# A change to a kernel

A Trainium2 kernel in Tile. Each change is traced through the code before it is run; then its result is given, and at the end why.

## The inputs

From the reference program:

~~~python
kernel_name = 'mk_perceiver_d2_seqx_r4_c8f04e'
~~~

The reference program's inputs, by name, type and shape:

~~~text
x: float32 [2, 256, 256]
ctx_1024: float32 [2, 4096, 256]
mask_1x1xSxS2_ik0: int32 [1, 1, 256, 4096]
L0_attn_W_DQ: float32 [256, 32]
L0_attn_b_DQ: float32 [32]
L0_attn_W_UQ: float32 [32, 1024]
L0_attn_b_UQ: float32 [1024]
L0_attn_W_DKV: float32 [256, 32]
L0_attn_b_DKV: float32 [32]
L0_attn_W_UK: float32 [32, 1024]
L0_attn_b_UK: float32 [1024]
L0_attn_W_UV: float32 [32, 1024]
L0_attn_b_UV: float32 [1024]
L0_attn_W_QR: float32 [32, 256]
L0_attn_b_QR: float32 [256]
L0_attn_W_KR: float32 [256, 32]
L0_attn_b_KR: float32 [32]
L0_attn_W_O: float32 [1024, 256]
L0_attn_b_O: float32 [256]
L0_ffn_gate_w: float32 [8, 256]
L0_ffn_we_gate: float32 [8, 256, 688]
L0_ffn_we_up: float32 [8, 256, 688]
L0_ffn_we_down: float32 [8, 688, 256]
L0_ffn_sw_gate: float32 [256, 688]
L0_ffn_sw_up: float32 [256, 688]
L0_ffn_sw_down: float32 [688, 256]
L1_xattn_w_out: float32 [256, 256]
L1_xattn_b_out: float32 [256]
L1_attn_Wq: float32 [256, 256]
L1_attn_bq: float32 [256]
L1_attn_Wk: float32 [256, 256]
L1_attn_bk: float32 [256]
L1_attn_Wv: float32 [256, 256]
L1_attn_bv: float32 [256]
L1_ffn_sim_matrix: float32 [256, 16]
L1_ffn_gates: float32 [16]
L1_ffn_q_proj: float32 [16, 256, 64]
L1_ffn_k_proj: float32 [16, 256, 64]
L1_ffn_v_proj: float32 [16, 256, 64]
L1_ffn_o_proj: float32 [16, 64, 256]
~~~

## The kernel

This version passes the check below. Parts that the changes do not touch are left out, as marked.

~~~python
import math
from contextlib import ExitStack
import concourse.bass as bass
import concourse.tile as tile
from concourse import mybir
from concourse.masks import make_identity
from concourse._compat import with_exitstack
F32 = mybir.dt.float32
BF16 = mybir.dt.bfloat16
I32 = mybir.dt.int32
AF = mybir.ActivationFunctionType
ALU = mybir.AluOpType
AX = mybir.AxisListType
PSUM = bass.MemoryType.PSUM
P = 128
B, S, D = 2, 256, 256
NT = 4
S2 = 4096
NKC = S2 // P
NEG = -1e20
@with_exitstack
def tile_perceiver(ctx: ExitStack, tc: tile.TileContext, t):
    nc = tc.nc
    def pool(es, name, bufs, space=None):
        kw = {} if space is None else {"space": space}
        return es.enter_context(tc.tile_pool(name=name, bufs=bufs, **kw))
# ... lines 27 to 30 left out
    def evac(out, in_):
        turn[0] ^= 1
        if turn[0]:
            nc.vector.tensor_copy(out, in_)
        else:
            nc.scalar.copy(out, in_)
    def bcast(ap, n):
        return ap.unsqueeze(len(ap.shape)).to_broadcast(list(ap.shape) + [n])
    x = cst.tile([P, NT, D], F32, name="x")
    xn = cst.tile([P, NT, D], F32, name="xn")
    xnT = cst.tile([P, 2, NT * P], F32, name="xnT")
    nc.sync.dma_start(x, t["x"].rearrange("b (q p) d -> p (b q) d", p=P))
    V = big.tile([P, B * NKC, 16 * 17 + 16], F32, name="V")
# ... lines 44 to 47 left out
    ident = cst.tile([P, P], F32, name="ident")
    make_identity(nc, ident)
    identb = cst.tile([P, P], BF16, name="identb")
    nc.vector.tensor_copy(identb, ident)
    eps = cst.tile([P, 1], F32, name="eps")
    nc.gpsimd.memset(eps, 1e-5)
    ones = cst.tile([P, P], F32, name="ones")
    nc.gpsimd.memset(ones, 1.0)
    upper = cst.tile([P, P], F32, name="upper")
# ... lines 57 to 60 left out
    falling = cst.tile([P, 16], F32, name="falling")
    nc.gpsimd.iota(falling, pattern=[[-1, 16]], base=16, channel_multiplier=0, allow_small_or_imprecise_dtypes=True)
    stack = cst.tile([P, 32], F32, name="stack")
    for g in range(4):
        nc.gpsimd.tensor_copy(stack[32 * g : 32 * g + 32, :], ident[32 * g : 32 * g + 32, 32 * g : 32 * g + 32])
    mvc = cst.tile([P, NT, 2], F32, name="mvc")
    mvd = cst.tile([P, NT, 2], F32, name="mvd")
    gw = cst.tile([P, 2, 8], F32, name="gw")
    ready = cst.tile([P, 1], F32, name="ready")
    def get_ready(func):
        tc.keep_in_program_order(nc.scalar.activation(ready, eps, func))
    def layernorm_stats(mv, sm, tt):
        st = sm.tile([P, 6], F32, name="st", bufs=2)
        nc.vector.bn_stats(st, x[:, tt, :])
        nc.vector.bn_aggr(mv[:, tt, :], st)
    def layernorm_T(es, tag, scale_rows=None, mv=None, then=None, between=None, turn=None):
        sm = pool(es, f"ln_{tag}", 1)
        pt, name = turn or (pool(es, f"lnp_{tag}", 2, PSUM), "ps_t")
        if mv is None:
            mv = sm.tile([P, NT, 2], F32, name="mv")
            for tt in range(NT):
                layernorm_stats(mv, sm, tt)
        rstd = sm.tile([P, NT], F32, name="rstd")
# ... lines 84 to 101 left out
    def transpose_tokens(pt, dst, src, name="ps_t"):
        for k in range(2):
            ps = pt.tile([P, NT * P], F32, name=name)
            for tt in range(NT):
                nc.tensor.transpose(
                    ps[:, tt * P : (tt + 1) * P], src[:, tt, k * P : (k + 1) * P], ident
                )
            evac(dst[:, k, :], ps)
    def chosen_two(sm, vals, n, tag, far):
        rank = falling[:, 0:n].unsqueeze(1).to_broadcast([P, NT, n])
        top = sm.tile([P, NT], F32, name=f"top{tag}")
        both = sm.tile([P, 2, NT, n], F32, name=f"sel{tag}")
        sel = [both[:, i] for i in range(2)]
        rest = sm.tile([P, NT, n], F32, name=f"rest{tag}")
        for i, v in enumerate((vals, rest)):
            s = sel[i]
            nc.vector.reduce_max(top, v, axis=AX.X)
            nc.vector.tensor_tensor(s, v, bcast(top, n), ALU.is_equal)
            nc.vector.tensor_tensor(s, s, rank, ALU.mult)
            nc.vector.reduce_max(top, s, axis=AX.X)
            nc.vector.tensor_tensor(s, s, bcast(top, n), ALU.is_equal)
            if i == 0:
                nc.vector.scalar_tensor_tensor(rest, s, -far, vals, op0=ALU.mult, op1=ALU.add)
        return both
    maskN = big.tile([P, 2, S2], BF16, name="maskN")
    maskA = big.tile([P, 8, S], BF16, name="maskA")
    maskM = big.tile([P, 24, S], I32, name="maskM")
    anyq = big.tile([P, 2], F32, name="anyq")
    anyb = big.tile([P, S], BF16, name="anyb")
    def step_tiles(s):
        return (2 - 2 * (s % 2), 3 - 2 * (s % 2)), s // 2
    added_tiles = sorted(step_tiles(s)[0][0] * 8 + 2 * step_tiles(s)[1] for s in (1, 3, 5, 7))
    by_vector = [step_tiles(6)[0][0] * 8 + 2 * step_tiles(6)[1]]
    ADDED = {kt: 2 * n for n, kt in enumerate(added_tiles)}
    KEPT = {kt: 2 * n for n, kt in enumerate(k for k in range(0, NKC, 2) if k not in ADDED)}
    TILES, ALWAYS = 15, 9
    dr = pool(ctx, "dram", 1, bass.MemoryType.DRAM)
    xnd = dr.tile([NT * P, D], F32, name="xnd")
    eod = dr.tile([TILES * P, D], F32, name="eod")
    onesd = dr.tile([8, P], F32, name="onesd")
    zerosd = dr.tile([4, 64], F32, name="zerosd")
    maxd = dr.tile([32, S], F32, name="maxd")
    nc.scalar.dma_start(onesd, ones[0:8, :])
    pad = cst.tile([P, 2, 32], F32, name="pad")
    nc.vector.memset(pad, 0.0)
    nc.scalar.dma_start(zerosd, pad[0:4].rearrange("p a b -> p (a b)"))
    mla = ExitStack()
    wm = pool(mla, "mla_w", 1)
    with ExitStack() as es:
# ... lines 151 to 153 left out
        FB = 1024
        def load_ctx(e, fb):
            ct = ctp.tile([P, 2, FB], F32, name="ct")
# ... lines 157 to 160 left out
            cn = ctp.tile([P, FB // P, D], F32, name="cn")
# ... lines 162 to 173 left out
        pa = pool(es, "pacc", 2, PSUM)
        w1 = wm.tile([P, 2, 2, 97], F32, name="w1")
        nc.vector.memset(w1, 0.0)
        b1 = wm.tile([97, 2], F32, name="b1")
        nc.vector.memset(b1, 0.0)
        for j, at, n in ((0, 0, "DQ"), (0, 64, "DQ"), (1, 0, "DKV"), (1, 64, "KR")):
# ... lines 180 to 186 left out
        wO = wt.tile([P, 8, D], F32, name="wO")
        nc.gpsimd.dma_start(wO, t["L0_attn_W_O"].rearrange("(h p) c -> p h c", p=P))
        wup = wt.tile([33, 3, 1024], F32, name="wup")
# ... lines 190 to 192 left out
        wqr = wt.tile([33, 256], F32, name="wqr")
        nc.gpsimd.dma_start(wqr[0:32, :], t["L0_attn_W_QR"])
        nc.gpsimd.dma_start(wqr[32:33, :], t["L0_attn_b_QR"].unsqueeze(0))
        up = wt.tile([P, 3, 8, 64], F32, name="up")
# ... lines 197 to 201 left out
        M = wm.tile([96, 8, 64], F32, name="M")
        nc.vector.memset(M, 0.0)
        N4 = wm.tile([P, 2, D], F32, name="N4")
        bO = wm.tile([P, D], F32, name="bO")
        nc.gpsimd.dma_start(bO, t["L0_attn_b_O"].partition_broadcast(P))
        with nc.allow_non_contiguous_dma(reason="small"):
            nc.gpsimd.dma_start(gw, t["gate_wT"].rearrange("(k p) e -> p k e", p=P))
        def factor(j):
            pv = pp.tile([P, 2, D], F32, name="ph").rearrange("p a b -> p (a b)").rearrange("p (h c) -> p h c", c=64)
            for h in range(8):
                nc.tensor.transpose(pv[:, h, 0:33], wup[:, j, h * P : (h + 1) * P], ident[0:33, 0:33])
            nc.scalar.copy(up[:, j, :, 0:33], pv[:, :, 0:33])
        def mla_weights():
            for j in range(1, 3):
                factor(j)
            pm = pp.tile([P, 2, D], F32, name="ph")
# ... lines 218 to 229 left out
            pn = pp.tile([P, 2, D], F32, name="ph")
# ... lines 231 to 237 left out
        def mla_bias():
            pb = pp.tile([P, 2, D], F32, name="ph")
# ... lines 240 to 245 left out
            rows = ctp.tile([P, 2, FB], F32, name="ct")[:, 0, 0:D]
            nc.scalar.copy(rows, pb[:, 0, :])
            pb = pp.tile([P, 2, D], F32, name="ph")
            nc.tensor.matmul(pb[:, 0, :], lhsT=ones, rhs=rows, start=True, stop=True)
            nc.vector.tensor_add(bO, pb[:, 0, :], bO)
        anyp = mp.tile([P, 2, 8], F32, name="anyp")
        def mask_part(i, pp):
            if i < 16:
                qb, c = i // 8, i % 8
                mi = mp.tile([P, 512], I32, name="mi", bufs=2)
                nc.scalar.dma_start(mi, t["mask"][0, 0, qb * P : (qb + 1) * P, c * 512 : (c + 1) * 512])
                dst = maskN[:, qb, c * 512 : (c + 1) * 512]
                nc.vector.tensor_scalar(dst, mi, 0.0, NEG, op0=ALU.is_equal, op1=ALU.mult)
                nc.vector.reduce_max(anyp[:, qb, c : c + 1], dst, axis=AX.X)
            elif i == 16:
                nc.vector.reduce_max(anyq, anyp, axis=AX.X)
                nc.vector.tensor_scalar(anyq, anyq, NEG / 2, None, op0=ALU.is_gt)
                rows = mp.tile([P, 2, P], F32, name="anyrows")
                nc.vector.tensor_copy(rows, bcast(anyq, P))
                pq = pp.tile([P, 2, D], F32, name="ph")
# ... lines 266 to 271 left out
            else:
                kt = 2 * (i - 17)
                mi = mp.tile([P, 512], I32, name="mi", bufs=2)
                v = mi.rearrange("p (n q) -> p n q", q=S)
                nc.scalar.dma_start(v, t["maskT"][kt * P : (kt + 2) * P, :].rearrange("(n p) q -> p n q", p=P))
                rows = anyb.unsqueeze(1).to_broadcast([P, 2, S])
                if kt in ADDED:
                    dst = maskA[:, ADDED[kt] : ADDED[kt] + 2, :]
                    nc.vector.scalar_tensor_tensor(dst, v, 0.0, rows, op0=ALU.is_equal, op1=ALU.mult)
                    nc.vector.tensor_scalar(dst, dst, NEG, None, op0=ALU.mult)
                else:
                    dst = maskM[:, KEPT[kt] : KEPT[kt] + 2, :]
                    nc.vector.scalar_tensor_tensor(dst, v, 0.0, rows, op0=ALU.is_equal, op1=ALU.mult)
                    nc.vector.tensor_scalar(dst, dst, -1.0, 1.0, op0=ALU.mult, op1=ALU.add)
        def columns(s):
            return 17 + min(16, max(0, (3 * (s - 20) + 1) // 2))
        pairs = [(e, fc) for e in range(B) for fc in range(0, NKC, 2)]
        acc = {}
        def second(e, fc, g, cn):
# ... lines 291 to 304 left out
        for e, fc in pairs:
# ... lines 306 to 310 left out
            if fc == 0:
                acc[e] = [pa.tile([P, D], F32, name=f"acc{qb}") for qb in range(2)]
            ct, cn = cts[(e, fb)]
            ph = pp.tile([P, 2, D], F32, name="ph")
# ... lines 315 to 321 left out
            g = gp.tile([P, 2, D], F32, name="g")
# ... lines 323 to 335 left out
    with ExitStack() as es:
# ... lines 337 to 342 left out
        scale = 1.0 / math.sqrt(128 + 32)
        cq = wk.tile([P, NT * P], F32, name="cq")
        ck_ = wk.tile([P, NT * P], F32, name="ck_")
        nc.gpsimd.memset(cq[96:128, :], 0.0)
        for j, (dst, m) in enumerate(((ck_, 96), (cq, 97))):
            jj = 1 - j
            pc = p_sc.tile([P, 512], F32, name="sc")
# ... lines 350 to 354 left out
        ckv = wk.tile([P, NT, 32], F32, name="ckv")
        G = wk.tile([P, 4, NT * P], F32, name="G")
        def keys_of(p):
            pg = p_sc.tile([P, 512], F32, name="sc")
            for j in range(2):
                nc.tensor.matmul(
                    pg[64 * j : 64 * j + 64, :], lhsT=M[:, 2 * p + j, :], rhs=ck_[0:96, :], start=True, stop=True
                )
            nc.vector.tensor_scalar_mul(G[:, p, :], pg, scale)
        def tokens_of_latents():
            pk = p_j.tile([P, D], F32, name="pj")[:, 0:P].rearrange("p (n c) -> p n c", c=32)
            for tt in range(NT):
                nc.tensor.transpose(pk[:, tt, :], ck_[0:32, tt * P : (tt + 1) * P], ident[0:32, 0:32])
            nc.vector.tensor_copy(ckv, pk)
        def scores(b, p):
            scs = [p_sc.tile([P, 2, S], F32, name="sc") for _ in range(2)]
# ... lines 371 to 378 left out
            for j in range(2):
                sc = scs[j]
                mx = wk2.tile([P, 2], F32, name="mx", bufs=4)
                nc.vector.tensor_reduce(mx, sc, axis=AX.X, op=ALU.max, negate=True)
                pr = wk2.tile([P, 2, S], F32, name="pr", bufs=6)
                den = wk2.tile([P, 2], F32, name="den", bufs=4)
# ... lines 385 to 393 left out
        uT = wk.tile([P, B, 2, S], F32, name="uT")
        def turned_probs(prs):
            prTs = []
            for j in range(2):
                pT = p_t.tile([P, 2, S], F32, name="pT")
# ... lines 399 to 403 left out
                prT = wk2.tile([P, 2, S], F32, name="prT", bufs=8)
# ... lines 405 to 407 left out
        def values(b, grp, prTs):
            pu = p_u.tile([P, S], F32, name="pu")
            for kb in range(2):
                for j in (3, 0, 1, 2):
                    nc.tensor.matmul(
                        pu[32 * j : 32 * j + 32, :], lhsT=ckv[:, 2 * b + kb, :], rhs=prTs[j][:, kb, :],
                        start=(kb == 0), stop=(kb == 1),
                    )
            nc.vector.tensor_copy(uT[:, b, grp, :], pu)
        def project_out(b):
            for qb in range(2):
                tt = b * 2 + qb
                px = p_j.tile([P, D], F32, name="pj")
                for grp in range(2):
                    nc.tensor.matmul(
                        px, lhsT=uT[:, b, grp, qb * P : (qb + 1) * P], rhs=N4[:, grp, :],
                        start=(grp == 0), stop=(grp == 1),
                    )
                nc.vector.tensor_add(x[:, tt, :], px, x[:, tt, :])
                layernorm_stats(mvc, wk, tt)
# ... lines 428 to 432 left out
        def finish_pair(b, p, prs):
            prTs, turned = turned_probs(prs)
            four.extend(prTs)
            if p % 2:
                with tc.issue_after(turned.ins):
                    values(b, p // 2, four)
                four.clear()
                if p == 3:
                    project_out(b)
# ... lines 442 to 454 left out
    with ExitStack() as es:
        wp = pool(es, "moe_w", 2)
        DF = 688
        NC6 = 6
        size = [P] * 5 + [DF - 5 * P]
        def load_expert(e, into=None):
# ... lines 461 to 466 left out
            wg, wu, wd = into or (
                wp.tile([P, 2, DF], F32, name="wg"), wp.tile([P, 2, DF], F32, name="wu"),
                wp.tile([P, NC6, D], F32, name="wd"),
# ... lines 470 to 479 left out
        sm = pool(es, "moe_s", 1)
# ... lines 481 to 483 left out
        steps = sm.tile([P, 4], F32, name="steps")
        nc.gpsimd.iota(steps, pattern=[[P, 4]], base=0, channel_multiplier=0, allow_small_or_imprecise_dtypes=True)
        place = sm.tile([P, P], F32, name="place")
        nc.gpsimd.iota(place, pattern=[[1, P]], base=1, channel_multiplier=0, allow_small_or_imprecise_dtypes=True)
        tiles = sm.tile([P, TILES], F32, name="tiles")
        nc.gpsimd.iota(tiles, pattern=[[1, TILES]], base=0, channel_multiplier=0, allow_small_or_imprecise_dtypes=True)
        token = sm.tile([P, NT], F32, name="token")
        nc.gpsimd.iota(token, pattern=[[P, NT]], base=0, channel_multiplier=1, allow_small_or_imprecise_dtypes=True)
        upto = sm.tile([P, 8, 8], F32, name="upto")
# ... lines 493 to 496 left out
        def token_tile(tt):
            return [xnT[:, k, tt * P : (tt + 1) * P] for k in range(2)]
        def up(xT, w):
            wg, wu, _ = w
            ga = ps.tile([P, 512], F32, name="ga")
            gb = ps.tile([P, 512], F32, name="gb")
            ua = ps.tile([P, 512], F32, name="ua")
# ... lines 504 to 506 left out
            h = hp.tile([P, DF], F32, name="h")
# ... lines 508 to 513 left out
        def turned(h):
            pT = ps.tile([P, 8, P], F32, name="pT")
            for c in range(NC6):
                m = size[c]
                nc.tensor.transpose(pT[0:m, c, :], h[:, c * P : c * P + m], ident)
            hT = hp.tile([P, NC6, P], F32, name="hT")
            nc.scalar.copy(hT[:, 0:4, :], pT[:, 0:4, :])
            nc.vector.tensor_copy(hT[:, 4, :], pT[:, 4, :])
            turned_last[0] = nc.vector.tensor_copy(hT[0 : size[5], 5, :], pT[0 : size[5], 5, :])
            return hT
        def down(hT, w):
            py = ps.tile([P, D], F32, name="py")
            for c in range(NC6):
                m = size[c]
                nc.tensor.matmul(py, lhsT=hT[0:m, c, :], rhs=w[2][0:m, c, :], start=(c == 0), stop=(c == NC6 - 1))
            return py
        def gathered(j, xg=None):
            xg = hp.tile([P, D], F32, name="xg") if xg is None else xg
            nc.gpsimd.indirect_dma_start(
                out=xg, out_offset=None, in_=xnd,
                in_offset=bass.IndirectOffsetOnAxis(ap=slot_token[:, j : j + 1], axis=0),
            )
            return xg
        def slot_tile(xg):
            px = ps2.tile([P, D], F32, name="px")
            for k in range(2):
                nc.tensor.transpose(px[:, k * P : (k + 1) * P], xg[:, k * P : (k + 1) * P], ident)
            xT = hp.tile([P, 2, P], F32, name="xT")
            nc.vector.tensor_copy(xT, px.rearrange("p (k q) -> p k q", k=2))
            return [xT[:, k, :] for k in range(2)]
        def keep(j, py):
            eo = hp.tile([P, D], F32, name="eo")
            nc.scalar.copy(eo, py)
            nc.scalar.dma_start(eod[j * P : (j + 1) * P, :], eo)
        def add_shared(tt, py):
            nc.vector.tensor_add(x[:, tt, :], py, x[:, tt, :])
        pl = ps2.tile([P, D], F32, name="px")[:, 0 : NT * 8].rearrange("p (n e) -> p n e", e=8)
# ... lines 551 to 556 left out
        prob = sm.tile([P, NT, 8], F32, name="prob")
        red = sm.tile([P, NT], F32, name="red")
# ... lines 559 to 564 left out
        two = chosen_two(sm, prob, 8, "moe", 4.0)
        chosen = sm.tile([P, NT, 8], F32, name="chosen")
# ... lines 567 to 569 left out
        pc = ps2.tile([P, D], F32, name="px")[:, 0:64].rearrange("p (a n e) -> p a n e", a=2, e=8)
# ... lines 571 to 573 left out
        before = sm.tile([P, NT + 1, 8], F32, name="before")
# ... lines 575 to 577 left out
        more = sm.tile([P, 8, 4], F32, name="more")
# ... lines 579 to 581 left out
        count = sm.tile([P, 8], F32, name="count")
        nc.vector.reduce_sum(count, more, axis=AX.X)
        sums = sm.tile([P, 8, 8], F32, name="sums")
        nc.vector.tensor_tensor(sums, upto, count.unsqueeze(1).to_broadcast([P, 8, 8]), ALU.mult)
        end = sm.tile([P, 8], F32, name="end")
        nc.vector.reduce_sum(end, sums, axis=AX.X)
        past = sm.tile([1, TILES, 8], F32, name="past")
# ... lines 589 to 591 left out
        which = sm.tile([1, TILES + 1], F32, name="which")
# ... lines 593 to 595 left out
        whichi = sm.tile([1, TILES + 1], I32, name="whichi")
        nc.vector.tensor_copy(whichi, which)
        rank = sm.tile([P, NT, 8], F32, name="rank")
        nc.vector.tensor_add(rank, pc[:, 1], before[:, 0:NT, :])
        part = sm.tile([P, 2, NT, 8], F32, name="part")
        nc.vector.tensor_tensor(part, two, rank.unsqueeze(1).to_broadcast([P, 2, NT, 8]), ALU.mult)
        rk = sm.tile([P, 2, NT], F32, name="rk")
# ... lines 603 to 607 left out
        tl = sm.tile([P, 2, NT], F32, name="tl")
        nc.vector.reduce_sum(tl, part, axis=AX.X)
        over = sm.tile([P, 2, NT, 3], F32, name="over")
# ... lines 611 to 613 left out
        dv = sm.tile([P, 2, NT], F32, name="dv")
# ... lines 615 to 617 left out
        inplace = sm.tile([P, 2, NT, P], F32, name="inplace")
        intile = sm.tile([P, 2, NT, TILES], F32, name="intile")
# ... lines 620 to 628 left out
        pt = ps2.tile([P, D], F32, name="px")[:, 0:TILES]
# ... lines 630 to 635 left out
        slot_token = sm.tile([P, TILES], I32, name="slot_token")
        nc.vector.tensor_copy(slot_token, pt)
        nc.vector.scalar_tensor_tensor(tl, tl, float(P), rk, op0=ALU.mult, op1=ALU.add)
        slot = sm.tile([P, 2, NT], I32, name="slot")
        nc.vector.tensor_scalar_add(slot, tl, -1.0)
        def expert_of(j):
            return nc.values_load(
                whichi[0:1, j : j + 1], engines=[mybir.EngineType.SP], min_val=0, max_val=7,
                skip_runtime_bounds_check_because="a sum of eight comparisons, at most seven by the minimum",
            )
# ... lines 646 to 656 left out
        def rest(j):
            with tc.If(n_tiles > j):
                load_expert(expert_of(j), shared)
                xg = hp.tile([P, D], F32, name="xgr", bufs=1)
                xT = slot_tile(gathered(j, xg))
                keep(j, down(turned(up(xT, shared)), shared))
                if j + 1 < TILES:
                    rest(j + 1)
# ... lines 665 to 671 left out
        G = {}
        for n, u in enumerate(work):
# ... lines 674 to 702 left out
            if u == ("e", 3):
                nc.vector.tensor_tensor(part, two, prob.unsqueeze(1).to_broadcast([P, 2, NT, 8]), ALU.mult)
                cw = sm.tile([P, 2, NT], F32, name="cw")
# ... lines 706 to 710 left out
            if u == ("e", ALWAYS - 1):
                for tt in range(NT):
                    for i in range(2):
                        G[tt, i] = hp.tile([P, D], F32, name="G", bufs=8)
# ... lines 715 to 719 left out
    wh = last.enter_context(tc.tile_pool(name="ha_w", bufs=1, side="right"))
    wq = wh.tile([P, 3, 2, D], F32, name="wq")
    bq = wh.tile([P, 3, 2], F32, name="bq")
    dft = wh.tile([P, 2, D], F32, name="dft")
    gates = wh.tile([P, 16], F32, name="gates")
    sig = wh.tile([P, 16], F32, name="sig")
    with ExitStack() as es:
        kp = pool(es, "xk", 1)
        sm = pool(es, "xa", 2)
        wk = pool(es, "xa1", 1)
        UNITS = [(b, h) for b in range(B) for h in range(16)]
        KEYS = 5
        kbuf = []
        for i in range(KEYS):
            kbuf.append(kp.tile([P, 1024], F32, name=f"keys{i}"))
        def load_keys(u):
            if u >= len(UNITS):
                return
            b, h = UNITS[u]
            for g in range(4):
                nc.sync.dma_start(
                    kbuf[u % KEYS][32 * g : 32 * g + 16, :],
                    t["ctxT"][b, 16 * h : 16 * h + 16, g * 1024 : (g + 1) * 1024],
                )
        def set_ones(i, queues):
            for g in range(4):
                queues[g % len(queues)].dma_start(
                    kbuf[i][32 * g + 16 : 32 * g + 32, :],
                    onesd.rearrange("a b -> (a b)").unsqueeze(0).to_broadcast([16, 1024]),
                )
# ... lines 750 to 752 left out
        wo = wk.tile([P, 2, D], F32, name="wo")
        nc.sync.dma_start(wo, t["w_outT"].rearrange("(k p) c -> p k c", p=P))
        bo = wk.tile([P, D], F32, name="bo")
        nc.gpsimd.dma_start(bo, t["L1_xattn_b_out"].partition_broadcast(P))
        QN = 5
        q0 = wk.tile([P, QN, S], F32, name="q0")
        with ExitStack() as es1:
            rooted = layernorm_T(es1, "d", scale_rows=anyq, mv=mvd, then=AF.Exp)
        def load_queries(u, queues):
# ... lines 762 to 765 left out
            for g in range(4):
                queues[g % len(queues)].dma_start(
                    q0[32 * g : 32 * g + 16, u % QN, :], xnT[p0 : p0 + 16, h // 8, b * S : (b + 1) * S]
                )
            if u >= QN:
                queues[0].dma_start(
                    q0[16:P:32, u % QN, :], zerosd.rearrange("a b -> (a b)").unsqueeze(0).to_broadcast([4, S])
                )
        with tc.issue_after(rooted.ins):
            nc.scalar.mul(q0[:, 1:, :], ones[:, 0:1].unsqueeze(2).to_broadcast([P, QN - 1, S]), 0.0)
        load_queries(1, (nc.sync, nc.scalar))
        for i in range(2, KEYS):
            set_ones(i, (nc.gpsimd,))
        for j, n in enumerate("qkv"):
            nc.sync.dma_start(wq[:, j], t[f"W{n}T"].rearrange("(k p) e -> p k e", p=P))
            with nc.allow_non_contiguous_dma(reason="biases by channel"):
                nc.sync.dma_start(bq[:, j, :], t[f"L1_attn_b{n}"].rearrange("(k p) -> p k", p=P))
        nc.sync.dma_start(dft, t["dft"].rearrange("(k p) e -> p k e", p=P))
        nc.sync.dma_start(gates, t["L1_ffn_gates"].partition_broadcast(P))
        p_s = pool(es, "xa_s", 2, PSUM)
        p_e = pool(es, "xa_e", 3, PSUM)
        p_a = pool(es, "xa_a", 1, PSUM)
        pa = p_a.tile([P, S], F32, name="pav")
        ao = xn
        LEAD = 12
        mxs = {}
        nc.vector.tensor_copy(pad[:, :, 0:16], xn[:, 0:2, 0:16])
        pt = p_e.tile([P, 512], F32, name="pe")[:, 0:S]
        for qb in range(2):
            for g in range(4):
# ... lines 796 to 798 left out
                )
        nc.vector.tensor_copy(q0[:, 0, :], pt)
        def max_mms(i):
            u, s = divmod(i, 8)
            b, h = UNITS[u]
            qb, c, gp = s // 4, (s // 2) % 2, s % 2
            if s == 3:
                load_keys(u + 2)
                load_queries(u + 2, (nc.sync,))
            if s == 0:
                mxs[u] = sm.tile([P, 2, 4], F32, name="mx", bufs=3)
            pm = p_s.tile([P, 2, 512], F32, name="pm")
            for j in range(2):
                g = 2 * gp + j
                nc.tensor.matmul(
                    pm[:, j, :], lhsT=q0[32 * g : 32 * g + 32, u % QN, qb * P : (qb + 1) * P],
                    rhs=kbuf[u % KEYS][32 * g : 32 * g + 32, c * 512 : (c + 1) * 512], start=True, stop=True,
                )
            junk = sm.tile([P, 2, 512], F32, name="junk", bufs=1)
            view = maskN[:, qb, :].rearrange("p (g c k) -> p g c k", g=4, c=2)[:, 2 * gp : 2 * gp + 2, c, :]
            nc.vector.tensor_tensor_reduce(
                out=junk, in0=pm, in1=view, scale=1.0, scalar=-3.0e38, op0=ALU.add, op1=ALU.max,
                accum_out=mxs[u][:, qb, s % 4 : s % 4 + 1],
            )
        def reduce_max_of(u):
            last_max = nc.vector.tensor_reduce(mneg[:, :, 0], mxs.pop(u), axis=AX.X, op=ALU.max, negate=True)
            rows = sm.tile([P, 2, 32], F32, name="mrows")
            nc.vector.transpose(rows.rearrange("p t i -> p (t i)"), mneg.rearrange("p t i -> p (t i)"))
            nc.sync.dma_start(maxd[u].rearrange("(t n i) -> n t i", t=2, n=4), rows[0:P:32])
            nc.sync.dma_start(q0[16:P:32, u % QN, :], maxd[u].unsqueeze(0).to_broadcast([4, S]))
            return last_max
        mneg = wk.tile([P, 2, 32], F32, name="mneg")
        nc.vector.memset(mneg, 0.0)
        av4 = wk.tile([P, 4, S], F32, name="av4")
        def finish(u):
            nc.scalar.copy(av4[:, u % 4, :], pa)
        def combine_four(u):
            pt = p_e.tile([P, 512], F32, name="pe")[:, 0:S]
            for n in range(4):
                nc.tensor.matmul(pt[32 * n : 32 * n + 32, :], lhsT=stack, rhs=av4[:, n, :], start=True, stop=True)
            avs = sm.tile([P, S], F32, name="avs")
            nc.scalar.copy(avs, pt)
            return avs
        def divide_four(u, avs):
            b, h = UNITS[u - 3]
            pt = p_e.tile([P, 512], F32, name="pe")[:, 0:S]
            for qb in range(2):
                nc.tensor.transpose(pt[:, qb * P : (qb + 1) * P], avs[:, qb * P : (qb + 1) * P], ident)
            ptv = pt.rearrange("p (t n w) -> p t n w", t=2, n=4)
            den = sm.tile([P, 2, 4], F32, name="den4")
            nc.vector.reciprocal(den, ptv[:, :, :, 16])
            return nc.vector.tensor_tensor(
                ao[:, 2 * b : 2 * b + 2, 16 * h : 16 * h + 64].rearrange("p t (n w) -> p t n w", w=16),
                ptv[:, :, :, 0:16], bcast(den, 16), ALU.mult,
            )
        def combine(u):
            b, h = UNITS[u]
            av = av4[:, u % 4, :]
            pt = p_e.tile([P, 512], F32, name="pe")
# ... lines 858 to 862 left out
            den = sm.tile([P, 2], F32, name="den")
            nc.vector.reciprocal(den, ptv[:, :, 16:17].rearrange("p t w -> p (t w)"))
            return nc.vector.tensor_tensor(
                ao[:, 2 * b : 2 * b + 2, 16 * h : 16 * h + 16], ptv[:, :, 0:16], bcast(den, 16), ALU.mult
            )
        held = []
        later = []
        done = summed = divided = None
        n_steps = 8 * len(UNITS)
        for T in range(-LEAD, n_steps + 4):
            i = T + LEAD
            tiles = []
            if 0 <= T < n_steps:
                u, s = divmod(T, 8)
                b, h = UNITS[u]
                gs, tp = step_tiles(s)
                for g in gs:
                    pe = p_e.tile([P, 512], F32, name="pe")
                    kt = g * 8 + 2 * tp
                    added = kt in ADDED
                    if added:
                        nc.tensor.matmul(
                            pe, lhsT=identb, rhs=maskA[:, ADDED[kt] : ADDED[kt] + 2, :].rearrange("p j q -> p (j q)"),
                            start=True, stop=False,
                        )
                    tiles.append((g, kt, pe, added))
            if i < n_steps:
                max_mms(i)
            for kt, e in later:
                mul = nc.vector.scalar_tensor_tensor(
                    e, e, 3.0e38, maskM[:, KEPT[kt] : KEPT[kt] + 2, :], op0=ALU.min, op1=ALU.mult
                )
                if divided is not None:
                    tc.add_manual_dep(
                        mul.ins, divided.ins.name,
                        mybir.DependencyInfo(mybir.DependencyClass.NoSync, mybir.DependencyReason.DATA),
                        reason="order",
                    )
            later = []
            if tiles:
                for j in range(2):
                    for g, kt, pe, added in tiles:
                        k0 = (2 * tp + j) * P
                        nc.tensor.matmul(
                            pe[:, j * S : (j + 1) * S], lhsT=kbuf[u % KEYS][32 * g : 32 * g + 32, k0 : k0 + P],
                            rhs=q0[32 * g : 32 * g + 32, u % QN, :], start=not added, stop=(j == 1 or not added),
                        )
                now = []
                for g, kt, pe, added in tiles:
                    e = sm.tile([P, 2, S], F32, name="e", bufs=10)
                    nc.scalar.activation(e.rearrange("p j q -> p (j q)"), pe, AF.Exp, scale=1.0 / 16.0)
                    if not added:
                        if kt in by_vector or (i >= n_steps and g == gs[0]):
                            later.append((kt, e))
                        else:
                            ei = e.bitcast(I32)
                            nc.gpsimd.tensor_tensor(ei, ei, maskM[:, KEPT[kt] : KEPT[kt] + 2, :], ALU.mult)
                    now.append((kt, e))
                if T == n_steps - 1:
                    tc.keep_in_program_order(nc.scalar.activation(sig, gates, AF.Exp, scale=-1.0))
                    nc.vector.tensor_scalar_add(sig, sig, 1.0)
                    nc.vector.reciprocal(sig, sig)
                    get_ready(AF.Sqrt)
            if summed is not None:
                divided = divide_four(*summed)
                summed = None
            if done is not None and done >= len(UNITS) - 4:
                divided = combine(done)
            elif done is not None and done % 4 == 3:
                summed = (done, combine_four(done))
            done = None
            if len(held) == 3 or (held and not tiles):
                hu, hs, ht = held.pop(0)
                hb, hh = UNITS[hu]
                for j in range(2):
                    for m, (kt, e) in enumerate(ht):
                        n = 2 * j + m
                        nc.tensor.matmul(
                            pa[32 * n : 32 * n + 32, :], lhsT=V[:, hb * NKC + kt + j, 17 * hh : 17 * hh + 32],
# ... lines 942 to 946 left out
            if tiles:
                held.append((u, s, now))
            if i % 8 == 7 and i < n_steps:
                last_max = reduce_max_of(i // 8)
                if i == 7:
                    with tc.issue_after(last_max.ins):
                        for tt in range(NT):
                            nc.vector.tensor_add(x[:, tt, :], x[:, tt, :], bo)
        wqe = wh.tile([P, 3, 2, D], F32, name="wqe")
        wqf = wqe.rearrange("p j m d -> p (j m d)")
        for n0 in (0, 8):
            pm = p_s.tile([P, 2, 512], F32, name="pm")
            pmf = pm.rearrange("p a b -> p (a b)")
            n1 = min(12, n0 + 8)
            for n in range(n0, n1):
# ... lines 962 to 969 left out
        for tt in range(NT):
            po = p_e.tile([P, D], F32, name="pe")
# ... lines 972 to 978 left out
    mvf = wl.tile([P, NT, 2], F32, name="mvf")
    WD = wl.tile([P, 3, 2, D], F32, name="WD")
    bD = wl.tile([P, 3, D], F32, name="bD")
    nc.gpsimd.memset(bD, 0.0)
    with ExitStack() as es:
        p_w = pool(es, "ha_w", 3, PSUM)
        for j in (1, 2, 0):
            pw = p_w.tile([P, 512], F32, name="pw")
# ... lines 987 to 993 left out
        for j in (1, 2, 0):
            pw = p_w.tile([P, 512], F32, name="pw")
# ... lines 996 to 1000 left out
    with ExitStack() as es:
        wk = pool(es, "ha", 1)
        wk2 = pool(es, "ha2", 2)
        idft = wk.tile([P, 2, D], F32, name="idft")
        nc.sync.dma_start(idft, t["idft"].rearrange("(k p) e -> p k e", p=P))
        sim = wl.tile([P, 2, 16], F32, name="sim")
        with nc.allow_non_contiguous_dma(reason="small"):
            nc.sync.dma_start(sim, t["L1_ffn_sim_matrix"].rearrange("(k p) e -> p k e", p=P))
        proj = wl.tile([P, 3, 2, 1024], F32, name="proj")
# ... lines 1010 to 1015 left out
        oproj = wl.tile([P, 8, D], F32, name="oproj")
# ... lines 1017 to 1021 left out
        NR = D // 2 + 1
        def spectrum(j, b):
            pf = ps.tile([P, 2, D], F32, name="pf")
            for tb in range(2):
                tt = 2 * b + tb
                for k in range(2):
                    nc.tensor.matmul(
                        pf[:, tb, :], lhsT=xnT[:, k, tt * P : (tt + 1) * P], rhs=WD[:, j, k, :],
                        start=(k == 0), stop=False,
                    )
                nc.tensor.matmul(pf[:, tb, :], lhsT=ones, rhs=bD[:, j, :], start=False, stop=True)
            return pf
        def magnitudes(eng, sq, tag):
            n = sq.shape[1]
            eng.tensor_tensor(sq[:, :, 1 : NR - 1], sq[:, :, 1 : NR - 1], sq[:, :, NR:D], ALU.add)
            mag = wk2.tile([P, n, NR], F32, name=f"mag{tag}")
            nc.scalar.activation(mag, sq[:, :, 0:NR], AF.Sqrt)
            return mag
        def product_real(out, tmp, a, b_, conj):
            nc.vector.tensor_mul(out[:, :, 0:NR], a[:, :, 0:NR], b_[:, :, 0:NR])
            nc.vector.tensor_mul(tmp, a[:, :, NR:D], b_[:, :, NR:D])
            orr = out[:, :, 1 : NR - 1]
            nc.vector.tensor_tensor(orr, orr, tmp, ALU.add if conj else ALU.subtract)
        def product_imag(out, tmp, a, b_, conj):
            oi = out[:, :, NR:D]
            nc.vector.tensor_mul(oi, a[:, :, NR:D], b_[:, :, 1 : NR - 1])
            nc.vector.tensor_mul(tmp, a[:, :, 1 : NR - 1], b_[:, :, NR:D])
            nc.vector.tensor_tensor(oi, oi, tmp, ALU.subtract if conj else ALU.add)
        xks = {}
        def keys_values(b, fk, fv):
            eng = nc.gpsimd if b else nc.vector
            ks = wk2.tile([P, 2, D], F32, name="ks")
            nc.scalar.copy(ks, fk)
            sq = wk2.tile([P, 4, D], F32, name="sqkv")
            nc.scalar.activation(sq[:, 0:2, :], fk, AF.Square)
            nc.scalar.activation(sq[:, 2:4, :], fv, AF.Square)
            xk = wk2.tile([P, 2, D], F32, name="xk")
            tmp = wk2.tile([P, 2, NR - 2], F32, name="tmp")
            product_real(xk, tmp, fv, ks, False)
            mag = magnitudes(eng, sq, "kv")
            tmp = wk2.tile([P, 2, NR - 2], F32, name="tmp")
# ... lines 1063 to 1070 left out
        def query_magnitudes(fq):
            sq = wk2.tile([P, 2, D], F32, name="sqq")
            nc.scalar.activation(sq, fq, AF.Square)
            mag = magnitudes(nc.gpsimd, sq, "q")
            nc.gpsimd.tensor_scalar_add(mag, mag, 1e-8)
            return mag
        def query_units(fq, mag):
            qn = wk2.tile([P, 2, D], F32, name="qn")
            nc.vector.reciprocal(mag, mag)
            nc.vector.tensor_mul(qn[:, :, 0:NR], fq[:, :, 0:NR], mag)
            nc.vector.tensor_mul(qn[:, :, NR:D], fq[:, :, NR:D], mag[:, :, 1 : NR - 1])
            return qn
        def running_sum(b):
            pc = ps2.tile([P, 2, D], F32, name="pc")
            nc.tensor.matmul(pc[:, 0, :], lhsT=upper, rhs=xks[b][:, 0, :], start=True, stop=True)
            nc.tensor.matmul(pc[:, 1, :], lhsT=ones, rhs=xks[b][:, 0, :], start=True, stop=False)
            nc.tensor.matmul(pc[:, 1, :], lhsT=upper, rhs=xks[b][:, 1, :], start=False, stop=True)
            return pc
        def back(b, pc, qn):
            z = wk2.tile([P, 2, D], F32, name="z")
            tmp = wk2.tile([P, 2, NR - 2], F32, name="tmp")
            product_real(z, tmp, pc, qn, True)
            tmp = wk2.tile([P, 2, NR - 2], F32, name="tmp")
            product_imag(z, tmp, pc, qn, True)
            pt = ps.tile([P, 2, S], F32, name="pf")
# ... lines 1096 to 1098 left out
            zT = wk2.tile([P, 2, S], F32, name="zT")
            nc.scalar.copy(zT, pt)
            po = ps.tile([P, 2, D], F32, name="pf")
# ... lines 1102 to 1121 left out
        sims = wl.tile([P, 2, 16], F32, name="sims")
# ... lines 1123 to 1126 left out
        pg = ps.tile([P, 2, D], F32, name="pf")
        for k in range(2):
            nc.tensor.matmul(pg[:, 0, 0:16], lhsT=ones, rhs=sims[:, k, :], start=(k == 0), stop=(k == 1))
        rs = wl.tile([P, 16], F32, name="rs")
# ... lines 1131 to 1135 left out
    with ExitStack() as es:
# ... lines 1137 to 1141 left out
        pa = pool(es, "me_a", 4, PSUM)
        E = 16
        sq = wk2.tile([P, D], F32, name="sq2")
        rn = wk.tile([P, NT], F32, name="rn")
# ... lines 1146 to 1148 left out
        early = wk.tile([P, 1], F32, name="early")
# ... lines 1150 to 1152 left out
        select = wk.tile([E, E, 64], F32, name="select")
        nc.gpsimd.tensor_copy(select, bcast(ident[0:E, 0:E], 64))
        selectf = select.rearrange("e f d -> e (f d)")
        causal = wk.tile([P, 2, S], F32, name="causal")
# ... lines 1157 to 1161 left out
        pg = pa.tile([P, 2, S], F32, name="pa")
# ... lines 1163 to 1168 left out
        lg = wk.tile([P, NT, E], F32, name="lg")
# ... lines 1170 to 1173 left out
        rw = wk.tile([P, NT, E], F32, name="rw")
        nc.vector.tensor_scalar_max(rw, lg, 0.0)
        red = wk.tile([P, NT], F32, name="red2")
# ... lines 1177 to 1179 left out
        two = chosen_two(wk, lg, E, "me", 1e4)
        sel = two[:, 0]
        nc.vector.tensor_add(sel, two[:, 0], two[:, 1])
        mask = wk.tile([P, NT, E], F32, name="mask")
        nc.vector.tensor_scalar(mask, lg, 0.0, None, op0=ALU.is_gt)
        none = wk.tile([P, NT], F32, name="none")
# ... lines 1186 to 1193 left out
        qkv = wk.tile([P, NT, 4, 64], F32, name="qkv")
        def project(tt, j):
            pp = pb.tile([P, 1024], F32, name="pp")
# ... lines 1197 to 1202 left out
            pw = wk2.tile([P, 1024], F32, name="pw", bufs=3)
# ... lines 1204 to 1215 left out
        def attention(b):
            tts = (2 * b, 2 * b + 1)
            pt = pa.tile([P, 2, S], F32, name="pa")
# ... lines 1219 to 1221 left out
            qkT = wk2.tile([64, 2, S], F32, name="qkT")
            nc.scalar.copy(qkT, pt[0:64])
            yield
            psc = pa.tile([P, 2, S], F32, name="pa")
# ... lines 1226 to 1229 left out
            sc = wk2.tile([P, 2, S], F32, name="sc2")
            mx = wk2.tile([P, 2], F32, name="mx2")
# ... lines 1232 to 1237 left out
            pr = wk2.tile([P, 2, S], F32, name="pr2")
            den = wk2.tile([P, 2], F32, name="den2")
# ... lines 1240 to 1246 left out
            pt = pa.tile([P, 2, S], F32, name="pa")
            for n, tt in enumerate(tts):
                nc.tensor.transpose(pt[0:E, 0, n * P : (n + 1) * P], rw[:, tt, :], ident)
            rwT = wk2.tile([E, S], F32, name="rwT")
            nc.scalar.copy(rwT, pt[0:E, 0, :])
            R = wk2.tile([P, 8, S], F32, name="R")
            for h in range(2):
                pR = pb.tile([P, 1024], F32, name="pp")
# ... lines 1255 to 1262 left out
            pt = pa.tile([P, 2, S], F32, name="pa")
# ... lines 1264 to 1266 left out
            prT = wk2.tile([P, 3 * P], F32, name="prT2")
            nc.scalar.copy(prT, pt.rearrange("p a b -> p (a b)")[:, 0 : 3 * P])
            yield
            pv = pa.tile([P, 2, S], F32, name="pa")
# ... lines 1271 to 1274 left out
            at = wk2.tile([P, S], F32, name="at")
# ... lines 1276 to 1281 left out
            po = pa.tile([P, 2, D], F32, name="pa")
# ... lines 1283 to 1303 left out
_AS_THEY_COME = [
# ... lines 1305 to 1311 left out
def _spectra():
    import numpy as np
    k, n = np.arange(D // 2 + 1), np.arange(D)
    angle = 2.0 * np.pi * np.outer(n, k) / D
    twice = np.where((k == 0) | (k == D // 2), 1.0, 2.0)
    dft = np.concatenate([np.cos(angle), -np.sin(angle[:, 1:-1])], axis=1)
    idft = np.concatenate([np.cos(angle) * twice, -2.0 * np.sin(angle[:, 1:-1])], axis=1).T / D
    return np.ascontiguousarray(dft.astype(np.float32)), np.ascontiguousarray(idft.astype(np.float32))
def kernel(**inputs):
# ... lines 1321 to 1335 left out
    for n, a in laid.items():
        a = np.ascontiguousarray(a)
        arrays[f"in_{n}"] = a
        t[n] = nc.dram_tensor(f"in_{n}", a.shape, mybir.dt.from_np(a.dtype), kind="ExternalInput").ap()
    t["out"] = nc.dram_tensor("out_0", (B, S, D), F32, kind="ExternalOutput").ap()
# ... lines 1341 to 1345 left out
~~~

## The check

Each version is built for the chip and then run in the instruction-level simulator with its race detector on. The run must end, and the outputs must be finite and agree with the reference within bounds. A version can fail by a data race, a semaphore race, a deadlock, NaN or inf, wrong values, a read of memory that it has not written, or a refusal by the build. The simulator fills memory that was never written with NaN and refuses most reads of bytes that still belong to an earlier tile. Tile gives a tile its slot at its first write; tiles of one tag take their slots in the order in which the code first writes them, while other ready work may be reordered; a deadlock over slots is found when the kernel is built. The race detector takes semaphore waits and drains, with what follows from them, as order. Queue order serves between TensorE's matmuls and transposes, except in the row-tile case below; on another engine it does not order a compute instruction's write after an earlier compute instruction's read, whatever the distance. It also counts as data races, when nothing orders them, two engines on one PSUM bank and 32-partition quadrant, reads included; two matmuls from different row tiles of one tiling mode into one bank and quadrant; and two Pool instructions in which different Q7 cores both read or both write the same 16 partitions, the cores being counted from each operand's start partition. A wait on an engine's compute instruction covers its earlier compute instructions. Most reads of SBUF or PSUM bytes last written under another tensor's name are refused, padding included.

## Change 1, to the kernel above

~~~diff
--- before.py
+++ after.py
@@ -128,12 +128,14 @@
     maskM = big.tile([P, 24, S], I32, name="maskM")
     anyq = big.tile([P, 2], F32, name="anyq")
     anyb = big.tile([P, S], BF16, name="anyb")
-    def step_tiles(s):
-        return (2 - 2 * (s % 2), 3 - 2 * (s % 2)), s // 2
-    added_tiles = sorted(step_tiles(s)[0][0] * 8 + 2 * step_tiles(s)[1] for s in (1, 3, 5, 7))
-    by_vector = [step_tiles(6)[0][0] * 8 + 2 * step_tiles(6)[1]]
-    ADDED = {kt: 2 * n for n, kt in enumerate(added_tiles)}
-    KEPT = {kt: 2 * n for n, kt in enumerate(k for k in range(0, NKC, 2) if k not in ADDED)}
+    def first_bank(s):
+        return 16 * (1 - s % 2) + 2 * (s // 2), 16 * (1 - s % 2) + 2 * (s // 2) + 1
+    def second_bank(s):
+        return 8 + s, 24 + s
+    BANKS = [first_bank(s) for s in range(8)] + [second_bank(s) for s in range(8)]
+    by_vector = [first_bank(s)[0] for s in (2, 6)]
+    ADDED = {first_bank(s)[0]: 2 * n for n, s in enumerate((1, 3, 5, 7))}
+    KEPT = {kt: 2 * n for n, kt in enumerate(b[0] for b in BANKS if b[0] not in ADDED)}
     TILES, ALWAYS = 15, 9
     dr = pool(ctx, "dram", 1, bass.MemoryType.DRAM)
     xnd = dr.tile([NT * P, D], F32, name="xnd")
@@ -270,10 +272,10 @@
                     nc.vector.tensor_scalar_mul(maskN[:, qb, :], maskN[:, qb, :], anyq[:, qb : qb + 1])
                 nc.vector.tensor_copy(anyb, pq[:, 0, :])
             else:
-                kt = 2 * (i - 17)
+                kt, k1 = BANKS[i - 17]
                 mi = mp.tile([P, 512], I32, name="mi", bufs=2)
                 v = mi.rearrange("p (n q) -> p n q", q=S)
-                nc.scalar.dma_start(v, t["maskT"][kt * P : (kt + 2) * P, :].rearrange("(n p) q -> p n q", p=P))
+                nc.scalar.dma_start(v, t["maskT"].rearrange("(n p) q -> p n q", p=P)[:, kt : k1 + 1 : k1 - kt, :])
                 rows = anyb.unsqueeze(1).to_broadcast([P, 2, S])
                 if kt in ADDED:
                     dst = maskA[:, ADDED[kt] : ADDED[kt] + 2, :]
@@ -782,15 +784,13 @@
                 nc.sync.dma_start(bq[:, j, :], t[f"L1_attn_b{n}"].rearrange("(k p) -> p k", p=P))
         nc.sync.dma_start(dft, t["dft"].rearrange("(k p) e -> p k e", p=P))
         nc.sync.dma_start(gates, t["L1_ffn_gates"].partition_broadcast(P))
-        p_s = pool(es, "xa_s", 2, PSUM)
-        p_e = pool(es, "xa_e", 3, PSUM)
-        p_a = pool(es, "xa_a", 1, PSUM)
-        pa = p_a.tile([P, S], F32, name="pav")
+        ahead = ExitStack()
+        p_s = pool(ahead, "xa_0", 4, PSUM)
         ao = xn
         LEAD = 12
         mxs = {}
         nc.vector.tensor_copy(pad[:, :, 0:16], xn[:, 0:2, 0:16])
-        pt = p_e.tile([P, 512], F32, name="pe")[:, 0:S]
+        pt = p_s.tile([P, 2, 512], F32, name="pm")[:, 0, 0:S]
         for qb in range(2):
             for g in range(4):
                 nc.tensor.matmul(
@@ -798,6 +798,12 @@
                     start=True, stop=True,
                 )
         nc.vector.tensor_copy(q0[:, 0, :], pt)
+        in_order = True
+        def place_mm(*args, **kw):
+            mm = nc.tensor.matmul(*args, **kw)
+            if in_order:
+                tc.keep_in_program_order(mm)
+            return mm
         def max_mms(i):
             u, s = divmod(i, 8)
             b, h = UNITS[u]
@@ -810,7 +816,7 @@
             pm = p_s.tile([P, 2, 512], F32, name="pm")
             for j in range(2):
                 g = 2 * gp + j
-                nc.tensor.matmul(
+                place_mm(
                     pm[:, j, :], lhsT=q0[32 * g : 32 * g + 32, u % QN, qb * P : (qb + 1) * P],
                     rhs=kbuf[u % KEYS][32 * g : 32 * g + 32, c * 512 : (c + 1) * 512], start=True, stop=True,
                 )
@@ -867,25 +873,54 @@
             )
         held = []
         later = []
+        EB = 10
         done = summed = divided = None
         n_steps = 8 * len(UNITS)
+        def behind(later_one, one):
+            tc.add_manual_dep(
+                later_one.ins, one.ins.name,
+                mybir.DependencyInfo(mybir.DependencyClass.Sync, mybir.DependencyReason.DATA), reason="bank",
+            )
+        def energies(u, pe, kt, j, added):
+            g, k0 = kt // 8, kt % 8 * P
+            return place_mm(
+                pe[:, j * S : (j + 1) * S], lhsT=kbuf[u % KEYS][32 * g : 32 * g + 32, k0 : k0 + P],
+                rhs=q0[32 * g : 32 * g + 32, u % QN, :], start=not added, stop=(j == 1 or not added),
+            )
+        def exponentials(pe, bank, added, on_vector):
+            kt = bank[0]
+            e = sm.tile([P, 2, S], F32, name="e", bufs=EB)
+            nc.scalar.activation(e.rearrange("p j q -> p (j q)"), pe, AF.Exp, scale=1.0 / 16.0)
+            if not added:
+                if on_vector:
+                    later.append((kt, e))
+                else:
+                    ei = e.bitcast(I32)
+                    nc.gpsimd.tensor_tensor(ei, ei, maskM[:, KEPT[kt] : KEPT[kt] + 2, :], ALU.mult)
+            return bank, e
+        open_bank = None
         for T in range(-LEAD, n_steps + 4):
             i = T + LEAD
-            tiles = []
-            if 0 <= T < n_steps:
+            if T == 0:
+                ahead.close()
+                p_s = pool(es, "xa_s", 2, PSUM)
+                p_e = pool(es, "xa_e", 3, PSUM)
+                p_a = pool(es, "xa_a", 1, PSUM)
+                pa = p_a.tile([P, S], F32, name="pav")
+            in_order = T < 4
+            tiles = 0 <= T < n_steps
+            if tiles:
                 u, s = divmod(T, 8)
                 b, h = UNITS[u]
-                gs, tp = step_tiles(s)
-                for g in gs:
-                    pe = p_e.tile([P, 512], F32, name="pe")
-                    kt = g * 8 + 2 * tp
-                    added = kt in ADDED
-                    if added:
-                        nc.tensor.matmul(
-                            pe, lhsT=identb, rhs=maskA[:, ADDED[kt] : ADDED[kt] + 2, :].rearrange("p j q -> p (j q)"),
-                            start=True, stop=False,
-                        )
-                    tiles.append((g, kt, pe, added))
+                bank = first_bank(s)
+                pe = p_e.tile([P, 512], F32, name="pe")
+                added = bank[0] in ADDED
+                if added:
+                    place_mm(
+                        pe, lhsT=identb,
+                        rhs=maskA[:, ADDED[bank[0]] : ADDED[bank[0]] + 2, :].rearrange("p j q -> p (j q)"),
+                        start=True, stop=False,
+                    )
             if i < n_steps:
                 max_mms(i)
             for kt, e in later:
@@ -900,24 +935,23 @@
                     )
             later = []
             if tiles:
-                for j in range(2):
-                    for g, kt, pe, added in tiles:
-                        k0 = (2 * tp + j) * P
-                        nc.tensor.matmul(
-                            pe[:, j * S : (j + 1) * S], lhsT=kbuf[u % KEYS][32 * g : 32 * g + 32, k0 : k0 + P],
-                            rhs=q0[32 * g : 32 * g + 32, u % QN, :], start=not added, stop=(j == 1 or not added),
-                        )
-                now = []
-                for g, kt, pe, added in tiles:
-                    e = sm.tile([P, 2, S], F32, name="e", bufs=10)
-                    nc.scalar.activation(e.rearrange("p j q -> p (j q)"), pe, AF.Exp, scale=1.0 / 16.0)
-                    if not added:
-                        if kt in by_vector or (i >= n_steps and g == gs[0]):
-                            later.append((kt, e))
-                        else:
-                            ei = e.bitcast(I32)
-                            nc.gpsimd.tensor_tensor(ei, ei, maskM[:, KEPT[kt] : KEPT[kt] + 2, :], ALU.mult)
-                    now.append((kt, e))
+                energies(u, pe, bank[0], 0, added)
+            if open_bank is not None:
+                ou, os, ope, onow, before = open_bank
+                half = os % 2
+                after = energies(ou, ope, second_bank(os)[half], half, False)
+                behind(after, before)
+                onow.append(exponentials(ope, second_bank(os), False, False))
+                open_bank = None
+            if tiles:
+                energies(u, pe, bank[1], 1, added)
+                ope = p_e.tile([P, 512], F32, name="pe")
+                half = 1 - s % 2
+                first_half = energies(u, ope, second_bank(s)[half], half, False)
+                before = nc.sync.nop()
+                behind(before, first_half)
+                now = [exponentials(pe, bank, added, bank[0] in by_vector or i >= n_steps)]
+                open_bank = (u, s, ope, now, before)
                 if T == n_steps - 1:
                     tc.keep_in_program_order(nc.scalar.activation(sig, gates, AF.Exp, scale=-1.0))
                     nc.vector.tensor_scalar_add(sig, sig, 1.0)
@@ -935,10 +969,10 @@
                 hu, hs, ht = held.pop(0)
                 hb, hh = UNITS[hu]
                 for j in range(2):
-                    for m, (kt, e) in enumerate(ht):
+                    for m, (bank, e) in enumerate(ht):
                         n = 2 * j + m
-                        nc.tensor.matmul(
-                            pa[32 * n : 32 * n + 32, :], lhsT=V[:, hb * NKC + kt + j, 17 * hh : 17 * hh + 32],
+                        place_mm(
+                            pa[32 * n : 32 * n + 32, :], lhsT=V[:, hb * NKC + bank[j], 17 * hh : 17 * hh + 32],
                             rhs=e[:, j, :], start=(hs == 0), stop=(hs == 7),
                         )
                 if hs == 7:
~~~

### Trace

1. The hunks, in order.
   - Mask tables: `step_tiles` gives way to `first_bank`, `second_bank` and `BANKS`. `by_vector`, `ADDED` and `KEPT` are rebuilt. They index `maskA` (8 slots) and `maskM` (24 slots).
   - `mask_part`: the DMA source becomes a stepped slice of `maskT`.
   - PSUM pools: pool `xa_0` (4 slots of tag `pm`) comes first. The initial `pt` moves to tag `pm`.
   - `place_mm` marks matmuls with `keep_in_program_order`. `max_mms` uses it.
   - Helpers `behind`, `energies` and `exponentials` are added. At `T == 0` the pools are switched.
   - The step body writes one `pe` per step. One `ope` bank is filled across two steps, with an SP `nop` between its halves.
   - The value matmuls index V by `bank[j]`.

2. Bank tables by hand.
   - `first_bank`: s=0 (16,17), s=1 (0,1), s=2 (18,19), s=3 (2,3), s=4 (20,21), s=5 (4,5), s=6 (22,23), s=7 (6,7).
   - `second_bank`: s=0 (8,24), up to s=7 (15,31).
   - Together they give 32 distinct key tiles, so every tile is used once per unit.
   - `ADDED` is {0:0, 2:2, 4:4, 6:6}, which ends at slot 8 of 8. `KEPT` has keys 16,18,20,22 and 8..15. These are twelve distinct keys with last slot 22, so `22:24` fits 24.

3. Does the mask loader fill the same pairs? `i - 17` runs over 16 banks, as the old `kt = 2 * (i - 17)` did for 0..30. The slice `kt : k1 + 1 : k1 - kt` is 16:18:1 for s=0, which is two blocks. For second_bank(0) it is 8:25:16, that is 8 and 24. For second_bank(7) it is 15:32:16, that is 15 and 31, inside 32. The shape stays [P, 2, S] with a contiguous last dim, and the DRAM side may step there. The calls of `mask_part` lie in omitted lines that this diff does not alter.

4. Key addresses. `g, k0 = kt // 8, kt % 8 * P`. Tile 24+s gives g=3, k0=s*128. Tile 8+s gives g=1. Tile 17 gives g=2, k0=128. `kbuf` row group g holds keys g*1024 onward, so these match. The later `V[:, hb * NKC + bank[j], ...]` takes the same tile number with `e[:, j, :]`, and `energies` wrote tile `bank[j]` to columns `j*S`. Mask, energies and values agree.

5. Row tiles in one bank. In `pe` both halves use one g (2 or 0), preceded on added steps by the K=128 identity matmul as in the old code. In `ope` the halves use g=3 and g=1, so an unordered pair would be a conflict. Step s even writes `half = 1 - s % 2` = 1 (g=3) first. The next iteration writes `half = os % 2` = 0 (g=1). For s odd it is g=1 into half 0, then g=3 into half 1. Each bank gets both halves.

6. Is that pair ordered by more than the queue? `before = nc.sync.nop()` and `behind(before, first_half)` make SP wait for the first matmul. `behind(after, before)` makes TensorE wait for the nop, class Sync. The argument order matches the passing `add_manual_dep(mul.ins, divided.ins.name, ...)`, where the first is the later one. The Trainium skill's PSUM page warns that a nop's increment does not report completion of its own engine's earlier work. Here the nop is on another engine and itself waits on an increment carried by the matmul. The chain is TensorE completion, SP, TensorE, which closes the conflict provided the builder keeps a nop that carries edges.

7. Written bits. The second half of `ope` uses `start=True`, which clears bits over the whole bank but not data. Nothing accumulates in it later, so the first half survives. On added steps, identity `start=True`, then both energies `start=False` accumulate, stop at j=1. Between them lie only writes to other banks, the second `ope` half included.

8. PSUM space. `xa_0` holds 4 slots of [P,2,512] F32, 4 KiB each: 16384 bytes, exactly eight banks. The old three pools in this place also took 4+3+1 = 8, so no outer PSUM pool is open. At `T == 0` `ahead.close()` precedes the new pools of the same 8 banks. `xa_0` is the last PSUM pool opened, so the stack order holds. `max_mms`, `finish` and `combine` read `p_s`, `pa` and `p_e` as closure names. The last two are first called at T ≥ 3, after their assignment.

9. Can a new tile overlap a live `pm`? Tiles for i=0..11 are read by `tensor_tensor_reduce`, and their releases depend on those reads. At T=0 the first writes into new tiles wait for releases. The VectorE reads need their own matmuls, `maskN` and the `junk` and `mx` slots, which earlier work frees, so no wait points back. The initial `pt` uses columns 0:S of the first bank of a `pm` slot, written by matmuls and read by `tensor_copy`. Only those bytes are read.

10. Does `place_mm` order create a cycle? It is active for T = -12..3. Program order there: unit 1 queries are loaded before the loop, and unit 2 queries are issued at i=3 ahead of their use at i=16. Energies of unit 0 at T=0 need the row 16 DMA from `reduce_max_of(0)`, issued at i=7, T=-5. Everything a marked matmul needs stands earlier in the code. `in_order` is rebound in the enclosing function, so the closure sees it turn False at T=4.

11. Slots of `pe`, three of them. First writes go pe(T), ope(T), pe(T+1), ope(T+1). At ope(T) the live ones are pe(T) and possibly ope(T-1), whose second matmul and exp come earlier in the code. That is three. A `combine` tile follows ope(T), when pe(T) and ope(T-1) already have their exp. pe(T+1) then needs one slot while ope(T) and the combine tile live. The completing writes need no new PSUM slot. No cycle results.

12. Slots of `e`, ten. At step T, before the pop, first and second of T-3, T-2 and T-1 plus first of T make seven. Pops free the oldest. The second exponential is appended to `onow`, the same list as `now` held in `held`. It is appended at T+1 and popped at T+3, so `ht` has two entries and n runs 0..3, each quadrant of `pa` started at hs=0.

13. Last trips. T = n_steps: `tiles` is False, `open_bank` of the last step is finished, then held pops run at n_steps, n_steps+1 and n_steps+2, and `combine` at n_steps+3, the last trip. `later` from step 254 (s=6) is handled at 255. Step 255 is an added bank and adds nothing. All masks precede their pops.

14. Does the late `ope` half read a reloaded buffer? Unit k's last half is at T=8k+8. The slot k%5 is overwritten by loads for k+5, issued at i with u=k+3, s=3, that is T=8k+15. The earlier load at T=8k+7 goes to slot (k+4)%5. Separate buffers, so the stale-operand question closes.

15. New SP nops. They stand between SP DMAs. The DMAs a step's `first_half` needs (keys, queries, maximum row) come from many steps earlier in the code, so SP does not wait for a matmul whose DMA lies behind the nop. Loads behind it are for units ahead.

16. Clobbered names: `bank` is rebound in the held loop after its uses, and `before` no longer serves the moe block. Both are harmless.

17. Weighing: no fault was found. The riskiest access is the second `ope` half from another row tile, closed by `behind(after, before)` with `behind(before, first_half)`. The remaining doubt is the builder's treatment of the nop and of the ordered matmuls. The forecast is a pass.

Verdict before the run: it passes the check (chance of passing: 77 in 100).

### Result

The version passed the check.

## Why change 1 passed

A near version failed with a data race:

~~~text
PsumBankConflict: PSUM bank conflict (core 0): PE WRITE(pe_2762) and the earlier PE WRITE(pe_2762) both use PSUM bank 6, partitions 0-31, and nothing orders them: the earlier instruction is PE instruction #832 and engine PE is only synchronized with PE instructions through #827. PSUM collision: two Tensor Engine matmuls from different row tiles (stationary operands at SBUF partitions 96 and 32, tiling mode 32x128) write the same PSUM bank quadrant (partitions 0-127 and 0-127) without ordering. The PE array runs different row tiles of one tiling mode concurrently; on trn2 this is NRT error 1004 (PSUM_COLLISION) at 4 or more fp32 columns per matmul and silently wrong sums at 1-2 columns.
[cut]
~~~

From that version to this one (the hunks that bear on the fault; one other is left out):

~~~diff
--- before.py
+++ after.py
@@ -804,4 +804,5 @@
             if in_order:
                 tc.keep_in_program_order(mm)
+            return mm
         def max_mms(i):
             u, s = divmod(i, 8)
@@ -876,7 +877,12 @@
         done = summed = divided = None
         n_steps = 8 * len(UNITS)
+        def behind(later_one, one):
+            tc.add_manual_dep(
+                later_one.ins, one.ins.name,
+                mybir.DependencyInfo(mybir.DependencyClass.Sync, mybir.DependencyReason.DATA), reason="bank",
+            )
         def energies(u, pe, kt, j, added):
             g, k0 = kt // 8, kt % 8 * P
-            place_mm(
+            return place_mm(
                 pe[:, j * S : (j + 1) * S], lhsT=kbuf[u % KEYS][32 * g : 32 * g + 32, k0 : k0 + P],
                 rhs=q0[32 * g : 32 * g + 32, u % QN, :], start=not added, stop=(j == 1 or not added),
@@ -932,7 +938,8 @@
                 energies(u, pe, bank[0], 0, added)
             if open_bank is not None:
-                ou, os, ope, onow = open_bank
+                ou, os, ope, onow, before = open_bank
                 half = os % 2
-                energies(ou, ope, second_bank(os)[half], half, False)
+                after = energies(ou, ope, second_bank(os)[half], half, False)
+                behind(after, before)
                 onow.append(exponentials(ope, second_bank(os), False, False))
                 open_bank = None
@@ -941,7 +948,9 @@
                 ope = p_e.tile([P, 512], F32, name="pe")
                 half = 1 - s % 2
-                energies(u, ope, second_bank(s)[half], half, False)
+                first_half = energies(u, ope, second_bank(s)[half], half, False)
+                before = nc.sync.nop()
+                behind(before, first_half)
                 now = [exponentials(pe, bank, added, bank[0] in by_vector or i >= n_steps)]
-                open_bank = (u, s, ope, now)
+                open_bank = (u, s, ope, now, before)
                 if T == n_steps - 1:
                     tc.keep_in_program_order(nc.scalar.activation(sig, gates, AF.Exp, scale=-1.0))
~~~

The change gives each `ope` bank two key tiles from different row tiles. `second_bank(s)` is `8 + s, 24 + s`, so `g, k0 = kt // 8, kt % 8 * P` gives g=1 (stationary operand at partition 32) and g=3 (partition 96). Both write one PSUM bank over partitions 0-127, a step apart. The old code and the new `pe` banks use one g for both halves, which protected them.

By the check's rule and the Trainium skill's PSUM page, queue order between TensorE writes is not enough across row tiles of one tiling mode in one bank and quadrant. The near version had only queue order. Its message names two writes of `pe_2762` from partitions 96 and 32. The earlier is PE #832, while PE was synchronized only through #827.

The passing version has `before = nc.sync.nop()`, `behind(before, first_half)` and `behind(after, before)`. SP waits for the first half, then the second half waits for SP. The nop runs on another engine and waits for the matmul, so its increment follows the matmul's completion. This is not the unsafe trailing nop on the producer's own queue.

One hunk of the near diff is left out above, so what it changes cannot be checked here. The `return` lines only hand the instructions to `behind`.

The other risks close too: the banks cover 32 distinct tiles, masks and V use the same tile numbers, and `xa_0` fills exactly eight banks and closes before the new pools.

On a chip. No chip run of this version is shown, and a pass in the simulator leaves that open.

The trace in hindsight. Steps 5 and 6 decided it: step 5 found the g=3 and g=1 pair in one bank, and step 6 closed it through SP. Recounted: 32 tiles, 12 kept banks ending at slot 22, 8 PSUM banks, 7 live `e` tiles of 10, the reload at T=8k+15 against the last read at T=8k+8, and the last `combine` at n_steps+3 all hold.

The result settles step 6's doubt whether the builder keeps a nop that carries edges, as well as steps 10, 11 and 15 on cycles. Step 15 reasoned from code order although ready work may be reordered, so it was partly a guess. Step 3 leaned on left-out calls of `mask_part`.

To carry over. When a change puts matmuls of one tiling mode whose stationary operands start in different 32-partition row groups into one PSUM bank and quadrant, look for a completion wait or an explicit drain between them, such as an edge through another engine, because queue order on TensorE does not serve there.
